# A change to a kernel

A Trainium2 kernel in Tile for eight cores. Each change is traced through the code before it is run; then its result is given, and at the end why.

## The inputs

From the reference program:

~~~python
kernel_name = 'mk_adj_resnorm_d4_adj_r2_d38b7b'
~~~

The reference program's inputs, by name, type and shape, before any split over the cores:

~~~text
x: bfloat16 [4096, 128]
adj: bfloat16 [4096, 4096]
L0_gnn_W1: bfloat16 [128, 128]
L0_gnn_b1: bfloat16 [128]
L0_gnn_W2: bfloat16 [128, 128]
L0_gnn_b2: bfloat16 [128]
L1_gnn_Wq: bfloat16 [128, 128]
L1_gnn_bq: bfloat16 [128]
L1_gnn_Wk: bfloat16 [128, 128]
L1_gnn_bk: bfloat16 [128]
L1_gnn_Wv: bfloat16 [128, 128]
L1_gnn_bv: bfloat16 [128]
L1_gnn_Ws: bfloat16 [128, 128]
L1_gnn_bs: bfloat16 [128]
L1_gnn_Wb: bfloat16 [384, 1]
L2_gnn_W: bfloat16 [128, 128]
L2_gnn_b: bfloat16 [128]
L3_gnn_d_list: bfloat16 [3, 4096]
L3_gnn_weight: bfloat16 [128, 128]
L3_gnn_filt: bfloat16 [3, 4096]
L3_gnn_bias: bfloat16 [128]
~~~

## The kernel

This version passes the check below. Parts that the changes do not touch are left out, as marked.

~~~python
from contextlib import ExitStack
from concourse import mybir
import concourse.bass as bass
from concourse.masks import make_identity
AF = mybir.ActivationFunctionType
OP = mybir.AluOpType
bf = mybir.dt.bfloat16
f32 = mybir.dt.float32
f16 = mybir.dt.float16
u32 = mybir.dt.uint32
i32 = mybir.dt.int32
AX = mybir.AxisListType
ALL = ("core_a", "core_b", "hbm")
GRP = [list(range(8))]
NS = 96
# ... lines 16 to 22 left out
def kernel(tc, ins, outs):
# ... lines 24 to 26 left out
    V, S, G, T = nc.vector, nc.scalar, nc.gpsimd, nc.tensor
    out = outs[0]
    def bcast(ap1, p=128):
        return ap1.unsqueeze(0).to_broadcast([p, ap1.shape[0]])
    def U(r, it):
        return (it // 2) * 16 + r * 2 + it % 2
    with ExitStack() as es0:
        P = es0.enter_context(tc.sbuf_pool(name="per", bufs=1))
        W = es0.enter_context(tc.sbuf_pool(name="wk", bufs=2))
        PA = es0.enter_context(tc.psum_pool(name="pa", bufs=2))
        PB = es0.enter_context(tc.psum_pool(name="pb", bufs=4))
        def big(dt=f32):
# ... lines 39 to 44 stand in the diff
                        for k, (d, s) in enumerate(pairs)]
                for k, (d, s) in enumerate(pairs):
                    cc.wait_inc(cc.sems[k], incs[k], acquire=[d])
        E = es0.enter_context(tc.sbuf_pool(name="early", bufs=1))
        an = [E.tile([128, 4096], bf, name=f"an{t}", tag=f"an{t}") for t in range(4)]
        av = [a[:].rearrange("p (r c f) -> p r f c", r=8, f=4) for a in an]
        Ar = A[:, :].rearrange("(p t) j -> t p j", t=4)
        pid = nc.scalar.partition_id()
        xl = P.tile([128, 4, 128], bf, name="xl")
        nc.scalar.dma_start(out=xl[:], in_=x[bass.ds(pid * 512, 512), :].rearrange("(p t) d -> p t d", t=4))
        for t in range(4):
            for g in range(2):
                nc.sync.dma_start(out=an[t][:, g * 2048:(g + 1) * 2048], in_=Ar[t, :, g * 2048:(g + 1) * 2048])
        def loadw(name):
# ... lines 59 to 64 stand in the diff
        for k, n in enumerate(("L0_gnn_b1", "L1_gnn_bk")):
            nc.sync.dma_start(out=cb[:, k:k + 1], in_=ins[n][:].unsqueeze(1))
        rb = P.tile([128, 7, 128], bf, name="rb")
        for k, n in enumerate(("L0_gnn_b2", "L1_gnn_bv", "L1_gnn_bs", "L2_gnn_b", "L3_gnn_bias", "L1_gnn_bq", "L1_gnn_bk")):
# ... lines 69 to 75 stand in the diff
        make_identity(nc, idf[:])
        idb = P.tile([128, 128], bf, name="idb")
        V.tensor_copy(idb[:], idf[:])
        idh = P.tile([128, 128], f16, name="idh")
        V.tensor_copy(idh[:], idf[:])
        onef = P.tile([128, 128], f32, name="onef")
# ... lines 82 to 90 stand in the diff
        iob = P.tile([128, 128], bf, name="iob")
# ... lines 92 to 130 stand in the diff
        for it in range(4):
# ... lines 132 to 137 stand in the diff
                for hf in range(2):
                    for n in range(16):
                        T.matmul(ps[hf][:, 0:256], lhsT=ys[c][:, n // 2, (n % 2) * 128:(n % 2) * 128 + 128],
# ... lines 141 to 149 stand in the diff
        V.tensor_copy(b1f[:], cb[:])
        zl = P.tile([128, 512], f16, name="zl", tag="h1")
        z2 = P.tile([128, 512], f32, name="z2", tag="gC")
        zd = P.tile([128, 512], f16, name="zd", tag="h2")
        sql = P.tile([64, 512], f16, name="sql", tag="h3")
        def zpost(hf, ps):
            sl = slice(hf * 256, (hf + 1) * 256)
            u1 = W.tile([128, 256], f16, name="u1", tag="t5")
            S.copy(u1[:], ps)
            pz = sm()
            T.matmul(pz[:, 0:256], lhsT=W1[:], rhs=u1[:], start=True, stop=True)
            zt = W.tile([128, 256], f32, name="zt", tag="t1")
# ... lines 162 to 196 stand in the diff
                    for h in range(2):
                        o = pt[:, h * 512:(h + 1) * 512]
# ... lines 199 to 278 stand in the diff
        kt = P.tile([128, 512], bf, name="kt", tag="h4")
# ... lines 280 to 285 stand in the diff
            u2 = W.tile([128, 256], bf, name="u2", tag="t5")
            S.copy(u2[:], ps)
            po = sm()
            pre = W.tile([128, 2, 128], f32, name="pre")
            for k in range(2):
# ... lines 291 to 297 stand in the diff
            S.copy(x1t[:, sl], pt[:, 0:256])
            pk = sm()
            T.matmul(pk[:, 0:256], lhsT=Wk[:], rhs=x1t[:, sl], start=True, stop=True)
            V.tensor_scalar(kt[:, sl], pk[:, 0:256], b1f[:, 1:2], None, OP.add)
# ... lines 302 to 409 stand in the diff
        kna = P.tile([128, 8, 4], f32, name="kna")
        exchange([(kna[:], nrm[:, 1, :])])
        V.tensor_reduce(nrm[:, 1, :], kna[:].rearrange("p r h -> p h r"), axis=AX.X, op=OP.max)
        pn = sm()
        for k in range(2):
            T.transpose(pn[0:4, k * 128:(k + 1) * 128], nrm[:, k, :], idf[:])
        m2 = P.tile([4, 2], f32, name="m2")
        V.tensor_reduce(m2[:], pn[0:4, 0:256].rearrange("p (k c) -> p k c", k=2), axis=AX.X, op=OP.max)
        V.tensor_mul(m2[:, 0:1], m2[:, 0:1], m2[:, 1:2])
        T.transpose(pn[0:1, 256:260], m2[:, 0:1], idf[0:4, 0:4])
        bd = P.tile([1, 4], f32, name="bd")
        V.tensor_scalar(bd[:], pn[0:1, 256:260], QK_BOUND * QK_BOUND, None, OP.is_le)
        bm = P.tile([1, 2], f32, name="bm")
        V.tensor_reduce(bm[:, 0:1], bd[:], axis=AX.X, op=OP.min)
# ... lines 424 to 480 stand in the diff
            V.tensor_add(tot[:], acc[hf][:, 0:264].rearrange("p (a c) -> p a c", a=8),
                         pvd[:, hf * 2:hf * 2 + 2, :, :].rearrange("p a h c -> p (a h) c"))
            dn = W.tile([128, 8], f32, name="dn")
            V.tensor_scalar(dn[:], tot[:, :, 32], 0.0, None, OP.is_equal)
            V.tensor_add(dn[:], dn[:], tot[:, :, 32])
            V.reciprocal(dn[:], dn[:])
            for k in range(2):
                V.tensor_mul(ob[:, hf * 2 + k, :].rearrange("p (c h) -> p h c", h=4), tot[:, k * 4:k * 4 + 4, 0:32],
# ... lines 489 to 493 left out
        x2 = P.tile([128, 4, 128], f32, name="x2", tag="gB")
        x2b = P.tile([128, 4, 128], bf, name="x2b", tag="h1")
        x3 = P.tile([128, 4, 128], f32, name="x3", tag="gC")
        x3b = P.tile([128, 4, 128], bf, name="x3b", tag="h4")
        n1 = P.tile([128, 4, 128], bf, name="n1", tag="h2")
        vs = P.tile([128, 4, 128], bf, name="vs", tag="h3")
        x4 = P.tile([128, 4, 128], bf, name="x4", tag="h0")
        blx = P.tile([128, 4], f32, name="blx")
        for it in range(4):
            tm = W.tile([128, 128], f32, name="tmg")
            V.tensor_tensor_reduce(tm[:], xr[:, it, :], wbx[:], 1.0, 0.0, OP.mult, OP.add, blx[:, it:it + 1])
        for hf in range(2):
            tl = slice(hf * 2, hf * 2 + 2)
            blo = W.tile([128, 2], f32, name="blo")
            for k in range(2):
                tm = W.tile([128, 128], f32, name="tmg")
                V.tensor_tensor_reduce(tm[:], ob[:, hf * 2 + k, :], wbo[:], 1.0, 0.0, OP.mult, OP.add, blo[:, k:k + 1])
# ... lines 511 to 516 stand in the diff
            V.tensor_sub(df[:], xr[:, tl, :], ob[:, tl, :])
            sm1 = W.tile([128, 2, 128], f32, name="sm1", tag="t2")
            V.tensor_add(sm1[:], ob[:, tl, :], x1[:, tl, :])
# ... lines 520 to 560 stand in the diff
        amul(xchg(x3b), l3a)
        V.tensor_add(x3[:], x3[:], rb[:, 4:5, :].to_broadcast([128, 4, 128]))
        def l3b(hf, ps):
            tl = slice(hf * 2, hf * 2 + 2)
            uu = W.tile([128, 256], f32, name="uuf", tag="t3")
            S.copy(uu[:], ps)
            po = sm()
            for k in range(2):
# ... lines 569 to 575 stand in the diff
        for c in range(2):
            nc.sync.dma_start(out=ov_[:, :, c * 256:(c + 1) * 256], in_=fin[c][:])
~~~

## The check

Each version is built for the chip and then run in the instruction-level simulator with its race detector on. The run must end, and the outputs must be finite and agree with the reference within bounds. A version can fail by a data race, a semaphore race, a deadlock, NaN or inf, wrong values, a read of memory that it has not written, or a refusal by the build. The simulator fills memory that was never written with NaN and refuses most reads of bytes that still belong to an earlier tile. Tile gives a tile its slot at its first write; tiles of one tag take their slots in the order in which the code first writes them, while other ready work may be reordered; a deadlock over slots is found when the kernel is built. The race detector takes semaphore waits and drains, with what follows from them, as order. Queue order serves between TensorE's matmuls and transposes, except in the row-tile case below; on another engine it does not order a compute instruction's write after an earlier compute instruction's read, whatever the distance. It also counts as data races, when nothing orders them, two engines on one PSUM bank and 32-partition quadrant, reads included; two matmuls from different row tiles of one tiling mode into one bank and quadrant; and two Pool instructions in which different Q7 cores both read or both write the same 16 partitions, the cores being counted from each operand's start partition. A wait on an engine's compute instruction covers its earlier compute instructions. Most reads of SBUF or PSUM bytes last written under another tensor's name are refused, padding included.

## Change 1, to the kernel above

~~~diff
--- before.py
+++ after.py
@@ -39,6 +39,8 @@
             return PA.tile([128, 1024 if dt == f32 else 2048], dt, name="bigps", tag="big")
         def sm(dt=f32):
             return PB.tile([128, 512 if dt == f32 else 1024], dt, name="smps", tag="sm")
+        def rpow(dst, src, mat):
+            G.tensor_tensor(out=dst, in0=src, in1=mat, op=OP.pow)
         def exchange(pairs):
             with tc.collective(replica_groups=GRP, shared_outs=[d for d, _ in pairs], sems=len(pairs)) as cc:
                 incs = [cc.remote_dma_broadcast_einops(d, s, remote_sem=cc.sems[k], repeat="R p f -> S p R f")
@@ -59,6 +61,7 @@
             w = P.tile([128, 128], bf, name=name)
             nc.sync.dma_start(out=w[:], in_=ins[name][:, :])
             return w
+        K = es0.enter_context(tc.sbuf_pool(name="topk", bufs=1))
         W1, W2, Wq, Wk, Wv, Ws, WL2, WL3 = [loadw(n) for n in (
             "L0_gnn_W1", "L0_gnn_W2", "L1_gnn_Wq", "L1_gnn_Wk", "L1_gnn_Wv", "L1_gnn_Ws", "L2_gnn_W", "L3_gnn_weight")]
         cb = P.tile([128, 2], bf, name="cb")
@@ -69,7 +72,7 @@
             nc.sync.dma_start(out=rb[:, k, :], in_=bcast(ins[n][:]))
         wb = P.tile([128, 3, 128], bf, name="wb")
         nc.sync.dma_start(out=wb[:].rearrange("p a b -> p (a b)"), in_=bcast(ins["L1_gnn_Wb"][:, :].rearrange("a b -> (a b)")))
-        dl = P.tile([3, 2, 512], bf, name="dl")
+        dl = P.tile([3, 2, 512], bf, name="dl", tag="xg")
         nc.sync.dma_start(out=dl[:, 0, :], in_=ins["L3_gnn_d_list"][:, :])
         nc.sync.dma_start(out=dl[:, 1, :], in_=ins["L3_gnn_filt"][:, :])
         idf = P.tile([128, 128], f32, name="idf")
@@ -82,9 +85,13 @@
         V.memset(onef[:], 1.0)
         oneb = P.tile([128, 128], bf, name="oneb")
         V.memset(oneb[:], 1.0)
-        eps = P.tile([128, 1], f32, name="eps")
-        V.memset(eps[:], 1e-5)
-        io = P.tile([128, 128], f32, name="io")
+        mhalf = P.tile([128, 4], f32, name="mhalf")
+        V.memset(mhalf[:], -0.5)
+        phalf = P.tile([128, 4], f32, name="phalf")
+        V.memset(phalf[:], 0.5)
+        warm = P.tile([128, 1], f32, name="warm")
+        S.activation(warm[:], onef[:, 0:1], AF.Exp)
+        io = P.tile([128, 128], f32, name="io", tag="oq")
         G.iota(io[:], pattern=[[1, 128]], base=0, channel_multiplier=0, allow_small_or_imprecise_dtypes=True)
         ioc = P.tile([128, 1], f32, name="ioc")
         G.iota(ioc[:], pattern=[[0, 1]], base=0, channel_multiplier=1, allow_small_or_imprecise_dtypes=True)
@@ -92,39 +99,60 @@
         V.tensor_copy(iob[:], io[:])
         upb = P.tile([128, 128], bf, name="upb")
         V.tensor_scalar(upb[:], io[:], ioc[:, 0:1], None, OP.is_gt)
+        iorep = K.tile([128, NS, 32], bf, name="iorep", tag="ts1")
+        V.tensor_copy(iorep[:], iob[:, 0:NS].unsqueeze(2).to_broadcast([128, NS, 32]))
         sqw = P.tile([128, 128], f16, name="sqw")
         V.memset(sqw[:], 0.0)
         V.memset(sqw[0:1, :], -16.0)
         V.memset(sqw[32:33, :], -16.0)
         vt = P.tile([128, 4, 4, 33], bf, name="vt")
         G.memset(vt[:, :, :, 32:33], 1.0)
+        pidv = nc.vector.partition_id()
         at = P.tile([128, 32, 512], bf, name="at")
         rs = P.tile([128, 4], f32, name="rs")
         d1 = P.tile([128, 4], f32, name="d1")
-        lnd = P.tile([128, 4], f32, name="lnd")
         yl = P.tile([128, 4, 128], f16, name="yl", tag="h0")
-        y1 = [W.tile([128, 8, 256], f16, name=f"ex{c}", tag=f"ex{c}") for c in range(2)]
-        for it in range(4):
+        y1 = [W.tile([128, 8, 128], f16, name=f"y1{t}", tag=f"y{t}", bufs=1) for t in range(4)]
+        cns = P.tile([128, 4, 32], f32, name="cns", tag="oh")
+        for it in range(4):
+            isl = slice(it * 128, (it + 1) * 128)
             for g in range(2):
                 pt = big(bf)
                 for b in range(16):
                     ch, r, k = b // 8, g * 4 + (b % 8) // 2, b % 2
                     T.transpose(pt[:, b * 128:(b + 1) * 128], av[it][:, r, 2 * ch + k, :], idb[:])
                 for ch in range(2):
-                    o = at[:, ch * 16 + g * 8:ch * 16 + g * 8 + 8, it * 128:(it + 1) * 128]
+                    o = at[:, ch * 16 + g * 8:ch * 16 + g * 8 + 8, isl]
                     i_ = pt[:, ch * 1024:(ch + 1) * 1024].rearrange("p (k c) -> p k c", k=8)
                     if ch == 0:
                         V.tensor_copy(o, i_)
                     else:
                         S.copy(o, i_)
             pr = sm()
-            for u in range(32):
-                T.matmul(pr[:, 0:1], lhsT=at[:, u, it * 128:(it + 1) * 128], rhs=oneb[:, 0:1], start=u == 0, stop=u == 31)
+            for n in range(32):
+                u = (n // 8 % 2) * 16 + n // 16 * 8 + n % 8
+                T.matmul(pr[:, 0:1], lhsT=at[:, u, isl], rhs=oneb[:, 0:1], start=n == 0, stop=n == 31)
             V.tensor_copy(rs[:, it:it + 1], pr[:, 0:1])
-            S.activation(lnd[:, it:it + 1], rs[:, it:it + 1], AF.Ln)
-            S.activation(d1[:, it:it + 1], lnd[:, it:it + 1], AF.Exp, scale=-0.5)
-            V.tensor_scalar_mul(yl[:, it, :], xl[:, it, :], d1[:, it:it + 1])
-        exchange([(y1[c][:], yl[:, 2 * c:2 * c + 2, :].rearrange("p k d -> p (k d)")) for c in range(2)])
+            rpow(d1[:, it:it + 1], rs[:, it:it + 1], mhalf[:, 0:1])
+            S.mul(yl[:, it, :], xl[:, it, :], d1[:, it:it + 1])
+            exchange([(y1[it][:], yl[:, it, :])])
+        for it in range(4):
+            isl = slice(it * 128, (it + 1) * 128)
+            for g in range(2):
+                mt = K.tile([128, 16, 128], bf, name=f"mt{it}{g}", tag=f"za{g}")
+                V.tensor_scalar(mt[:], at[:, g * 16:(g + 1) * 16, isl], 0.0, None, OP.not_equal)
+                pc = sm()
+                for k in range(16):
+                    T.matmul(pc[:, k:k + 1], lhsT=mt[:, k, :], rhs=oneb[:, 0:1], start=True, stop=True)
+                V.tensor_copy(cns[:, it, g * 16:(g + 1) * 16], pc[:, 0:16])
+        dsc = P.tile([3, 512], f32, name="dsc", tag="oht")
+        V.tensor_mul(dsc[:], dl[:, 0, :], dl[:, 0, :])
+        V.tensor_mul(dsc[:], dsc[:], dl[:, 1, :])
+        psc = sm()
+        for it in range(4):
+            T.matmul(psc[:, it:it + 1], lhsT=dsc[:].rearrange("j (p t) -> j t p", t=4)[:, it, :], rhs=onef[0:3, 0:1], start=True, stop=True)
+        scl = P.tile([128, 4], f32, name="scl")
+        V.tensor_copy(scl[:], psc[:, 0:4])
         pd = sm()
         dg = P.tile([128, 4, 128], f32, name="dg", tag="gA")
         dbc = P.tile([128, 512], f32, name="dbc", tag="gB")
@@ -132,6 +160,17 @@
             V.tensor_scalar_mul(dg[:, it, :], idf[:], d1[:, it:it + 1])
             T.matmul(pd[:, it * 128:(it + 1) * 128], lhsT=onef[:], rhs=dg[:, it, :], start=True, stop=True)
         S.copy(dbc[:], pd[:])
+        def amul4(ys, extra, post):
+            ps = [sm(), sm()]
+            for t in range(4):
+                for hf in range(2):
+                    for r in range(8):
+                        T.matmul(ps[hf][:, 0:256], lhsT=ys[t][:, r, 0:128], rhs=at[:, U(r, t), hf * 256:(hf + 1) * 256],
+                                 start=t == 0 and r == 0, stop=t == 3 and r == 7 and extra is None)
+                    if t == 3:
+                        if extra is not None:
+                            extra(hf, ps[hf])
+                        post(hf, ps[hf][:, 0:256])
         def amul(ys, post):
             ps = [sm(), sm()]
             for c in range(2):
@@ -141,9 +180,37 @@
                                  rhs=at[:, c * 16 + n, hf * 256:(hf + 1) * 256], start=c == 0 and n == 0, stop=c == 1 and n == 15)
                     if c == 1:
                         post(hf, ps[hf][:, 0:256])
-        K = es0.enter_context(tc.sbuf_pool(name="topk", bufs=1))
+        dv = P.tile([128, 4], f32, name="dv")
+        dnz = P.tile([128, 4], f32, name="dnz")
+        for it in range(4):
+            blk = an[it][:, bass.ds(pidv * 512, 512)].rearrange("p (c f) -> p f c", f=4)[:, it, :]
+            dm = W.tile([128, 128], bf, name="dm", tag="t5")
+            V.tensor_tensor_reduce(dm[:], blk, idb[:], 1.0, 0.0, OP.mult, OP.add, dv[:, it:it + 1])
+            V.tensor_sub(blk, blk, dm[:])
+        V.tensor_scalar(dnz[:], dv[:], 0.0, None, OP.not_equal)
+        for it in range(4):
+            col = cns[:, it, bass.ds(pidv * 2 + U(0, it), 1)]
+            V.tensor_sub(col, col, dnz[:, it:it + 1])
+        fl = P.tile([128, 128], bf, name="fl")
+        V.tensor_scalar(fl[:], cns[:].rearrange("p a b -> p (a b)"), 1.0, None, OP.min)
+        pp = sm()
+        T.matmul(pp[:, 0:128], lhsT=upb[:], rhs=fl[:], start=True, stop=False)
+        for it in range(1, 4):
+            for i2 in range(it):
+                T.matmul(pp[:, it * 32:(it + 1) * 32], lhsT=oneb[:], rhs=fl[:, i2 * 32:(i2 + 1) * 32], start=False, stop=it == 3 and i2 == 2)
+        ptot = sm()
+        for it in range(4):
+            T.matmul(ptot[:, 0:32], lhsT=oneb[:], rhs=fl[:, it * 32:(it + 1) * 32], start=it == 0, stop=it == 3)
+        pos1 = P.tile([128, 128], f32, name="pos1", tag="oq")
+        V.scalar_tensor_tensor(pos1[:], pp[:, 0:128], 1.0, fl[:], OP.add, OP.mult)
+        posm = P.tile([128, 128], bf, name="posm")
+        V.tensor_scalar(posm[:], pos1[:], 256.0, -1.0, OP.min, OP.add)
+        totm = P.tile([128, 1], f32, name="totm")
+        V.tensor_reduce(totm[:], ptot[:, 0:32], axis=AX.X, op=OP.max)
+        sel = [P.tile([128, NS, 32], bf, name=f"sel{it}") for it in range(4)]
+        def mksel(it):
+            V.tensor_tensor(sel[it][:], iorep[:], posm[:, it * 32:(it + 1) * 32].unsqueeze(1).to_broadcast([128, NS, 32]), OP.is_equal)
         sqa = [K.tile([128, 8, 256], f16, name=f"sqa{c}", tag=f"sqa{c}") for c in range(2)]
-        za = [K.tile([128, 8, 256], f16, name=f"za{c}", tag=f"za{c}") for c in range(2)]
         for c in range(2):
             G.memset(sqa[c][64:128, :, :], 0.0)
         b1f = P.tile([128, 2], f32, name="b1f")
@@ -162,35 +229,42 @@
             V.tensor_mul(zt[:], pz[:, 0:256], dbc[:, sl])
             V.tensor_scalar(zt[:], zt[:], b1f[:, 0:1], None, OP.add)
             V.scalar_tensor_tensor(zl[:, sl], zt[:], 0.1, zt[:], OP.mult, OP.max)
-            V.tensor_mul(z2[:, sl], zl[:, sl], zl[:, sl])
+            S.activation(z2[:, sl], zl[:, sl], AF.Square)
             pq = sm()
             T.matmul(pq[0:64, 0:256], lhsT=onef[:, 0:64], rhs=z2[:, sl], start=True, stop=True)
             V.tensor_scalar_mul(sql[:, sl], pq[0:64, 0:256], 1.0 / 16)
             V.scalar_tensor_tensor(sql[32:64, sl], pq[32:64, 0:256], 1.0 / 16, sql[32:64, sl], OP.mult, OP.subtract)
             S.mul(zd[:, sl], zl[:, sl], 2.0)
-        amul(y1, zpost)
+        mksel(0)
+        amul4(y1, None, zpost)
+        za = [K.tile([128, 8, 256], f16, name=f"za{c}", tag=f"za{c}") for c in range(2)]
         pairs = []
         for c in range(2):
             sl = slice(c * 256, (c + 1) * 256)
             pairs += [(za[c][:], zl[:, sl]), (sqa[c][0:64, :, :], sql[:, sl])]
         exchange(pairs)
+        for it in range(1, 4):
+            mksel(it)
         psq = sm()
         for it in range(4):
             T.matmul(psq[:, it:it + 1], lhsT=z2[:, it * 128:(it + 1) * 128], rhs=onef[:, 0:1], start=True, stop=True)
         sqn = P.tile([128, 4], f32, name="sqn")
         V.tensor_copy(sqn[:], psq[:, 0:4])
+        top2 = P.tile([128, 4, 16], f32, name="top2")
         top = P.tile([128, 4, 8], f32, name="top")
         idx = P.tile([128, 4, 8], u32, name="idx")
-        jx = P.tile([128, 4, 8], u32, name="jx")
+        jx = P.tile([128, 4, 4], u32, name="jx")
         xg = P.tile([128, 16, 128], bf, name="xg", tag="xg")
         se = P.tile([128, 4, 4], f32, name="se")
         d2 = P.tile([128, 4], f32, name="d2")
         y2l = P.tile([128, 4, 129], f16, name="y2l")
-        y2 = [P.tile([128, 8, 129], f16, name=f"y2{t}", tag=f"y2{t}") for t in range(4)]
+        y2 = [W.tile([128, 8, 129], f16, name=f"y2{t}", tag=f"y{t}", bufs=1) for t in range(4)]
         ipf = P.tile([128, 4, 4], f32, name="ipf")
         iqf = P.tile([128, 4, 4], f32, name="iqf")
-        for it in range(4):
-            ts_ = K.tile([128, 8, 4, 128], f32, name=f"ts{it}", tag=f"ts{it % 2}")
+        tss = {}
+        def scores(it):
+            ts_ = K.tile([128, 16, 256], f32, name=f"ts{it}", tag=f"ts{it % 2}")
+            tss[it] = ts_
             for c in range(2):
                 for q in range(2):
                     pt = big()
@@ -199,80 +273,122 @@
                         r = q * 4 + h * 2
                         T.matmul(o, lhsT=zd[:, it * 128:(it + 1) * 128], rhs=za[c][:, r:r + 2, :], start=True, stop=False)
                         T.matmul(o, lhsT=sqw[:], rhs=sqa[c][:, r:r + 2, :], start=False, stop=True)
-                    S.copy(ts_[:, q * 4:q * 4 + 4, 2 * c:2 * c + 2, :], pt[:].rearrange("p (r k c) -> p r k c", r=4, k=2))
-            tsf = ts_[:].rearrange("p a b c -> p (a b c)")
-            V.max(top[:, it, :], tsf)
-            V.max_index(idx[:, it, :], top[:, it, :], tsf)
+                    dst = ts_[:, c * 8 + q * 4:c * 8 + q * 4 + 4, :].rearrange("p a b -> p (a b)")
+                    if it == 0 and q == 1:
+                        V.tensor_copy(dst, pt[:])
+                    else:
+                        S.copy(dst, pt[:])
+        def chain(it):
             sv = W.tile([128, 4], f32, name="sv")
             V.tensor_scalar(sv[:], top[:, it, 0:4], sqn[:, it:it + 1], -1.0, OP.subtract, OP.mult)
             V.tensor_scalar(sv[:], sv[:], 0.0, 1e-10, OP.max, OP.add)
             sr = W.tile([128, 4], f32, name="sr")
-            S.activation(sr[:], sv[:], AF.Ln)
-            S.activation(sr[:], sr[:], AF.Exp, scale=0.5)
+            rpow(sr[:], sv[:], phalf[:])
             ss = W.tile([128, 1], f32, name="ss")
             S.activation(se[:, it, :], sr[:], AF.Exp, scale=-0.5, accum_out=ss[:])
-            S.activation(ss[:], ss[:], AF.Ln, bias=rs[:, it:it + 1])
-            S.activation(d2[:, it:it + 1], ss[:], AF.Exp, scale=-0.5)
+            G.tensor_tensor(out=ss[:], in0=ss[:], in1=rs[:, it:it + 1], op=OP.add)
+            rpow(d2[:, it:it + 1], ss[:], mhalf[:, 0:1])
+            S.mul(y2l[:, it, 0:128], xl[:, it, :], d2[:, it:it + 1])
             S.copy(y2l[:, it, 128:129], d2[:, it:it + 1])
-            S.mul(y2l[:, it, 0:128], xl[:, it, :], d2[:, it:it + 1])
-            exchange([(y2[it][:], y2l[:, it, :])])
-            ja, jb, jc = [W.tile([128, 8], u32, name=f"j{n}") for n in "abc"]
-            V.tensor_scalar(ja[:], idx[:, it, :], 127, None, OP.bitwise_and)
-            V.tensor_copy(ipf[:, it, :], ja[:, 0:4])
-            V.tensor_scalar(jb[:], idx[:, it, :], 7, None, OP.logical_shift_right)
-            V.tensor_copy(iqf[:, it, :], jb[:, 0:4])
-            V.tensor_scalar(ja[:], ja[:], 2, None, OP.logical_shift_left)
-            V.tensor_scalar(jb[:], jb[:], 3, None, OP.bitwise_and)
-            V.tensor_scalar(jc[:], idx[:, it, :], 0xE00, None, OP.bitwise_and)
+        def rows(it):
+            ja, jb, jc, jd = [W.tile([128, 4], u32, name=f"j{n}") for n in "abcd"]
+            i4 = idx[:, it, 0:4]
+            V.tensor_scalar(ja[:], i4, 127, 2, OP.bitwise_and, OP.logical_shift_left)
+            V.tensor_scalar(jb[:], i4, 7, 1, OP.logical_shift_right, OP.bitwise_and)
+            V.tensor_scalar(jc[:], i4, 1, 0xE00, OP.logical_shift_left, OP.bitwise_and)
+            V.tensor_scalar(jd[:], i4, 10, 2, OP.logical_shift_right, OP.bitwise_and)
             V.tensor_tensor(ja[:], ja[:], jb[:], OP.bitwise_or)
+            V.tensor_tensor(jc[:], jc[:], jd[:], OP.bitwise_or)
             V.tensor_tensor(jx[:, it, :], ja[:], jc[:], OP.bitwise_or)
             for r in range(4):
                 G.indirect_dma_start(out=xg[:, it * 4 + r, :], out_offset=None, in_=x[:, :],
                                      in_offset=bass.IndirectOffsetOnAxis(ap=jx[:, it, r:r + 1], axis=0))
+            V.tensor_scalar(jb[:], i4, 127, None, OP.bitwise_and)
+            V.tensor_copy(ipf[:, it, :], jb[:])
+            V.tensor_scalar(jd[:], i4, 7, None, OP.logical_shift_right)
+            V.tensor_copy(iqf[:, it, :], jd[:])
         oht = P.tile([128, 16, 128], f16, name="oht", tag="oht")
-        for it in range(4):
+        oq = P.tile([128, 16, 32], f32, name="oq", tag="gA")
+        def onehots(it):
             pt = sm(f16)
             for r in range(4):
-                oh = W.tile([128, 128], f16, name="oh")
+                oh = W.tile([128, 128], f16, name="oh", tag="ohw")
                 V.tensor_scalar(oh[:], iob[:], ipf[:, it, r:r + 1], None, OP.is_equal)
                 T.transpose(pt[:, r * 128:(r + 1) * 128], oh[:], idh[:])
+                V.tensor_scalar(oq[:, it * 4 + r, :], iob[:, 0:32], iqf[:, it, r:r + 1], None, OP.is_equal)
             S.copy(oht[:, it * 4:it * 4 + 4, :], pt[:, 0:512].rearrange("p (k c) -> p k c", k=4))
-        oq = P.tile([128, 16, 32], f32, name="oq", tag="gA")
-        for n in range(16):
-            V.tensor_scalar(oq[:, n, :], iob[:, 0:32], iqf[:, n // 4, n % 4:n % 4 + 1], None, OP.is_equal)
-        d2h = P.tile([128, 8, 4], f16, name="d2h")
+        scores(0)
+        for it in range(4):
+            tsf = tss[it][:].rearrange("p a b -> p (a b)")
+            if it == 0:
+                for c in range(2):
+                    V.max(top2[:, it, c * 8:(c + 1) * 8], tsf[:, c * 2048:(c + 1) * 2048])
+                V.max(top[:, it, :], top2[:, it, :])
+            else:
+                V.max(top[:, it, :], tsf)
+            if it < 3:
+                scores(it + 1)
+            chain(it)
+            exchange([(y2[it][:], y2l[:, it, :])])
+            V.max_index(idx[:, it, :], top[:, it, :], tsf)
+            rows(it)
+            onehots(it)
+        mselh = [P.tile([128, 16, NS], bf, name=f"msel{c}") for c in range(2)]
+        for g in range(8):
+            pm = sm()
+            for k in range(4):
+                u = g * 4 + k
+                ch, r, kk = u // 16, (u % 16) // 2, u % 2
+                for it in range(4):
+                    T.matmul(pm[:, k * NS:(k + 1) * NS], lhsT=av[it][:, r, 2 * ch + kk, :], rhs=sel[it][:, :, u], start=it == 0, stop=it == 3)
+            S.activation(mselh[g // 4][:, g % 4 * 4:g % 4 * 4 + 4, :].rearrange("p a b -> p (a b)"), pm[:, 0:4 * NS], AF.Sign)
+            if g % 4 == 3:
+                mf = mselh[g // 4][:].rearrange("p a b -> p (a b)")
+                S.activation(mf, mf, AF.Square)
+        seltt = [E.tile([NS, 8, 512], bf, name=f"selt{t}", tag=f"an{t}") for t in range(4)]
+        for u2 in range(16):
+            pt = sm(bf)
+            for n in range(8):
+                u, it = u2 * 2 + n // 4, n % 4
+                T.transpose(pt[0:NS, n * 128:(n + 1) * 128], sel[it][:, :, u], idb[:])
+            S.copy(seltt[u2 // 4][:, u2 % 4 * 2:u2 % 4 * 2 + 2, :].rearrange("p a b -> p (a b)"), pt[0:NS, :])
+        d2h = P.tile([128, 2, 8, 2], f16, name="d2h")
         for t in range(4):
-            V.tensor_copy(d2h[:, :, t], y2[t][:, :, 128])
+            V.tensor_copy(d2h[:, t // 2, :, t % 2], y2[t][:, :, 128])
         pl = sm()
         for n in range(16):
-            T.matmul(pl[:, n * 32:(n + 1) * 32], lhsT=oht[:, n, :], rhs=d2h[:].rearrange("p a b -> p (a b)"), start=True, stop=True)
+            T.matmul(pl[:, n * 32:(n + 1) * 32], lhsT=oht[:, n, :], rhs=d2h[:].rearrange("p a b c -> p (a b c)"), start=True, stop=True)
         V.tensor_mul(oq[:], oq[:], pl[:].rearrange("p (n c) -> p n c", n=16))
         d2g = P.tile([128, 16], f32, name="d2g")
         V.tensor_reduce(d2g[:], oq[:], axis=AX.X, op=OP.add)
         co = P.tile([128, 16], f32, name="co")
         V.tensor_mul(co[:], se[:].rearrange("p a b -> p (a b)"), d2g[:])
-        st = P.tile([128, 4, 128], f16, name="st", tag="h0")
-        for it in range(4):
-            acc = W.tile([128, 128], f32, name="acc")
-            V.tensor_scalar_mul(acc[:], xg[:, it * 4, :], co[:, it * 4:it * 4 + 1])
-            for r in range(1, 4):
-                o = acc[:] if r < 3 else st[:, it, :]
-                V.scalar_tensor_tensor(o, xg[:, it * 4 + r, :], co[:, it * 4 + r:it * 4 + r + 1], acc[:], OP.mult, OP.add)
-        def ln(pre, dsts):
+        dco = P.tile([128, 16, 128], f16, name="dco", tag="oht")
+        for n in range(16):
+            if n % 4 == 3:
+                S.mul(dco[:, n, :], idh[:], co[:, n:n + 1])
+            else:
+                V.tensor_scalar_mul(dco[:, n, :], idh[:], co[:, n:n + 1])
+        def ln(pre, dst, late=None):
             mv = W.tile([128, 2, 2], f32, name="mv")
             for k in range(2):
                 bs = W.tile([128, 6], f32, name="bs")
                 V.bn_stats(bs[:], pre[:, k, :])
                 V.bn_aggr(mv[:, k, :], bs[:])
-            rl = W.tile([128, 2], f32, name="rl")
-            S.activation(rl[:], mv[:, :, 1], AF.Ln, bias=eps[:, 0:1])
+            ve = W.tile([128, 2], f32, name="ve")
+            V.tensor_scalar_add(ve[:], mv[:, :, 1], 1e-5)
             rstd = W.tile([128, 2], f32, name="rstd")
-            S.activation(rstd[:], rl[:], AF.Exp, scale=-0.5)
-            for dst in dsts:
-                for k in range(2):
-                    V.tensor_scalar(dst[:, k, :], pre[:, k, :], mv[:, k, 0:1], rstd[:, k:k + 1], OP.subtract, OP.mult)
+            rpow(rstd[:], ve[:], mhalf[:, 0:2])
+            for d in (dst, late):
+                if d is not None:
+                    for k in range(2):
+                        V.tensor_scalar(d[:, k, :], pre[:, k, :], mv[:, k, 0:1], rstd[:, k:k + 1], OP.subtract, OP.mult)
         xb = P.tile([128, 4, 128], f32, name="xb", tag="gC")
         V.tensor_add(xb[:], xl[:], rb[:, 0:1, :].to_broadcast([128, 4, 128]))
+        rbs = P.tile([128, 7, 128], bf, name="rbs")
+        V.tensor_scalar_mul(rbs[:], rb[:], 1.0 / 128)
+        def bias_mm(ps, k):
+            T.matmul(ps, lhsT=oneb[:], rhs=rbs[:, k, :], start=True, stop=False)
         x1 = P.tile([128, 4, 128], f32, name="x1")
         x1b = P.tile([128, 4, 128], bf, name="x1b", tag="h1")
         x1t = P.tile([128, 512], bf, name="x1t", tag="h2")
@@ -280,6 +396,11 @@
         kn = P.tile([128, 4, 128], bf, name="kn")
         qn = P.tile([128, 4, 128], bf, name="qn")
         xr = P.tile([128, 4, 128], f32, name="xr")
+        def l0extra(hf, ps):
+            for k in range(2):
+                for r in range(4):
+                    n = (hf * 2 + k) * 4 + r
+                    T.matmul(ps[:, k * 128:(k + 1) * 128], lhsT=xg[:, n, :], rhs=dco[:, n, :], start=False, stop=k == 1 and r == 3)
         def l0post(hf, ps):
             sl = slice(hf * 256, (hf + 1) * 256)
             tl = slice(hf * 2, hf * 2 + 2)
@@ -291,7 +412,7 @@
                 it = hf * 2 + k
                 T.matmul(po[:, k * 128:(k + 1) * 128], lhsT=u2[:, k * 128:(k + 1) * 128], rhs=W2[:], start=True, stop=True)
                 V.scalar_tensor_tensor(pre[:, k, :], po[:, k * 128:(k + 1) * 128], d2[:, it:it + 1], xb[:, it, :], OP.mult, OP.add)
-            ln(pre[:], [x1b[:, tl, :], x1[:, tl, :]])
+            ln(pre[:], x1b[:, tl, :], x1[:, tl, :])
             pt = sm(bf)
             for k in range(2):
                 T.transpose(pt[:, k * 128:(k + 1) * 128], x1b[:, hf * 2 + k, :], idb[:])
@@ -302,108 +423,94 @@
             pv = sm()
             for k in range(2):
                 s2 = slice((hf * 2 + k) * 128, (hf * 2 + k + 1) * 128)
-                T.matmul(pv[:, k * 128:(k + 1) * 128], lhsT=x1t[:, s2], rhs=Wv[:], start=True, stop=True)
-                V.tensor_add(vt[:, hf * 2 + k, :, 0:32], pv[:, k * 128:(k + 1) * 128].rearrange("p (h c) -> p h c", h=4),
-                             rb[:, 1, :].rearrange("p (h c) -> p h c", h=4))
-        ps2 = [sm(), sm()]
-        for t in range(4):
-            for hf in range(2):
-                for r in range(8):
-                    T.matmul(ps2[hf][:, 0:256], lhsT=y2[t][:, r, 0:128], rhs=at[:, U(r, t), hf * 256:(hf + 1) * 256],
-                             start=t == 0 and r == 0, stop=False)
-        for hf in range(2):
-            for k in range(2):
-                T.matmul(ps2[hf][:, k * 128:(k + 1) * 128], lhsT=st[:, hf * 2 + k, :], rhs=idh[:], start=False, stop=k == 1)
-            l0post(hf, ps2[hf][:, 0:256])
-        ka = [W.tile([128, 8, 256], bf, name=f"ka{c}", tag=f"ex{c}") for c in range(2)]
-        va = [P.tile([128, 8, 264], bf, name=f"va{c}") for c in range(2)]
+                bias_mm(pv[:, k * 128:(k + 1) * 128], 1)
+                T.matmul(pv[:, k * 128:(k + 1) * 128], lhsT=x1t[:, s2], rhs=Wv[:], start=False, stop=True)
+            S.copy(vt[:, tl, :, 0:32], pv[:, 0:256].rearrange("p (k h c) -> p k h c", k=2, h=4))
+        amul4(y2, l0extra, l0post)
+        ka = [K.tile([128, 8, 256], bf, name=f"ka{c}", tag=f"za{c}") for c in range(2)]
+        va = [K.tile([128, 8, 264], bf, name=f"va{c}", tag=f"sqa{c}") for c in range(2)]
         pairs = []
         for c in range(2):
             pairs += [(ka[c][:], kt[:, c * 256:(c + 1) * 256]), (va[c][:], vt[:, 2 * c:2 * c + 2, :, :].rearrange("p a h c -> p (a h c)"))]
         exchange(pairs)
-        pk, pq, px = sm(), sm(), sm()
-        for it in range(4):
-            sl = slice(it * 128, (it + 1) * 128)
-            T.matmul(pq[:, sl], lhsT=x1t[:, sl], rhs=Wq[:], start=True, stop=True)
-        for it in range(4):
-            sl = slice(it * 128, (it + 1) * 128)
-            T.matmul(pk[:, sl], lhsT=x1t[:, sl], rhs=Wk[:], start=True, stop=True)
-        for it in range(4):
-            sl = slice(it * 128, (it + 1) * 128)
-            T.matmul(px[:, sl], lhsT=x1t[:, sl], rhs=Ws[:], start=True, stop=True)
-        def badd(o, p, k):
-            V.tensor_add(o[:], p[:].rearrange("p (t c) -> p t c", t=4), rb[:, k:k + 1, :].to_broadcast([128, 4, 128]))
-        qf = P.tile([128, 4, 128], f32, name="qf", tag="gB")
-        badd(qf, pq, 5)
-        S.mul(qn[:], qf[:], 32.0 ** -0.5)
-        badd(kn, pk, 6)
-        badd(xr, px, 2)
-        pidv = nc.vector.partition_id()
-        cnt = sm()
-        for it in range(4):
-            for g in range(4):
-                mt = W.tile([128, 8, 128], bf, name="mt")
-                V.tensor_scalar(mt[:], at[:, g * 8:(g + 1) * 8, it * 128:(it + 1) * 128], 0.0, None, OP.not_equal)
-                for k in range(8):
-                    c = it * 32 + g * 8 + k
-                    T.matmul(cnt[:, c:c + 1], lhsT=mt[:, k, :], rhs=oneb[:, 0:1], start=True, stop=True)
-        cns = P.tile([128, 4, 32], f32, name="cns")
-        V.tensor_copy(cns[:].rearrange("p a b -> p (a b)"), cnt[:, 0:128])
-        dv = P.tile([128, 4], f32, name="dv")
-        dnz = P.tile([128, 4], f32, name="dnz")
-        for it in range(4):
-            blk = an[it][:, bass.ds(pidv * 512, 512)].rearrange("p (c f) -> p f c", f=4)[:, it, :]
-            dm = W.tile([128, 128], bf, name="dm")
-            V.tensor_tensor_reduce(dm[:], blk, idb[:], 1.0, 0.0, OP.mult, OP.add, dv[:, it:it + 1])
-            V.tensor_sub(blk, blk, dm[:])
-        V.tensor_scalar(dnz[:], dv[:], 0.0, None, OP.not_equal)
-        for it in range(4):
-            col = cns[:, it, bass.ds(pidv * 2 + U(0, it), 1)]
-            V.tensor_sub(col, col, dnz[:, it:it + 1])
-        fl = P.tile([128, 128], bf, name="fl")
-        V.tensor_scalar(fl[:], cns[:].rearrange("p a b -> p (a b)"), 1.0, None, OP.min)
-        pp = sm()
-        T.matmul(pp[:, 0:128], lhsT=upb[:], rhs=fl[:], start=True, stop=False)
-        for it in range(1, 4):
-            for i2 in range(it):
-                T.matmul(pp[:, it * 32:(it + 1) * 32], lhsT=oneb[:], rhs=fl[:, i2 * 32:(i2 + 1) * 32], start=False, stop=it == 3 and i2 == 2)
-        ptot = sm()
-        for it in range(4):
-            T.matmul(ptot[:, 0:32], lhsT=oneb[:], rhs=fl[:, it * 32:(it + 1) * 32], start=it == 0, stop=it == 3)
-        posm = P.tile([128, 128], f32, name="posm")
-        V.scalar_tensor_tensor(posm[:], pp[:, 0:128], 1.0, fl[:], OP.add, OP.mult)
-        V.tensor_scalar(posm[:], posm[:], -1.0, None, OP.add)
-        totm = P.tile([128, 1], f32, name="totm")
-        V.tensor_reduce(totm[:], ptot[:, 0:32], axis=AX.X, op=OP.max)
-        selh = [K.tile([128, 2, 32, NS], bf, name=f"sel{c}", tag=f"ts{c}") for c in range(2)]
-        sel = [selh[it // 2][:, it % 2, :, :] for it in range(4)]
-        for it in range(4):
-            for u in range(32):
-                eng = G if it == 3 else V
-                eng.tensor_scalar(sel[it][:, u, :], iob[:, 0:NS], posm[:, it * 32 + u:it * 32 + u + 1], None, OP.is_equal)
-        mselh = [K.tile([128, 16, NS], bf, name=f"msel{c}", tag=f"za{c}") for c in range(2)]
+        def proj(w, k):
+            ps = sm()
+            for it in range(4):
+                sl = slice(it * 128, (it + 1) * 128)
+                bias_mm(ps[:, sl], k)
+                T.matmul(ps[:, sl], lhsT=x1t[:, sl], rhs=w[:], start=False, stop=True)
+            return ps[:].rearrange("p (t c) -> p t c", t=4)
+        S.mul(qn[:], proj(Wq, 5), 32.0 ** -0.5)
+        qs = K.tile([128, 8, 4 * NS], bf, name="qs", tag="ts0")
         for g in range(8):
-            pm = sm()
+            pq = sm()
+            for it in range(4):
+                T.matmul(pq[:, 0:4 * NS].rearrange("p (k s) -> p k s", k=4), lhsT=qn[:, it, :],
+                         rhs=sel[it][:, :, g * 4:g * 4 + 4].rearrange("p s k -> p k s"), start=it == 0, stop=it == 3)
+            if g % 2:
+                V.tensor_copy(qs[:, g, :], pq[:, 0:4 * NS])
+            else:
+                S.copy(qs[:, g, :], pq[:, 0:4 * NS])
+        acc = [sm(), sm()]
+        pbs = {}
+        def att_scores(g):
+            pb = P.tile([128, 4, 4, NS], bf, name=f"pb{g}", tag=("xg", "oht")[g % 2])
+            pbs[g] = pb
+            scs = [big(), big()]
             for k in range(4):
                 u = g * 4 + k
-                ch, r, kk = u // 16, (u % 16) // 2, u % 2
-                for it in range(4):
-                    T.matmul(pm[:, k * NS:(k + 1) * NS], lhsT=av[it][:, r, 2 * ch + kk, :], rhs=sel[it][:, u, :], start=it == 0, stop=it == 3)
-            sg = W.tile([128, 4 * NS], bf, name="sg", tag="t1")
-            S.activation(sg[:], pm[:, 0:4 * NS], AF.Sign)
-            S.activation(mselh[g // 4][:, g % 4 * 4:g % 4 * 4 + 4, :].rearrange("p a b -> p (a b)"), sg[:], AF.Square)
-        seltt = [E.tile([NS, 8, 512], bf, name=f"selt{t}", tag=f"an{t}") for t in range(4)]
-        for u2 in range(16):
-            pt = sm(bf)
-            for n in range(8):
-                u, it = u2 * 2 + n // 4, n % 4
-                T.transpose(pt[0:NS, n * 128:(n + 1) * 128], sel[it][:, u, :], idb[:])
-            eng = S.copy if u2 % 4 else V.tensor_copy
-            eng(seltt[u2 // 4][:, u2 % 4 * 2:u2 % 4 * 2 + 2, :].rearrange("p a b -> p (a b)"), pt[0:NS, :])
-        sq1 = P.tile([128, 4, 4, 32], f32, name="sq1", tag="y20")
+                c, n = u // 16, u % 16
+                for h in range(4):
+                    hs = slice(h * 32, (h + 1) * 32)
+                    b = (h % 2) * 512 + k * NS
+                    T.matmul(scs[h // 2][:, b:b + NS], lhsT=ka[c][hs, n // 2, (n % 2) * 128:(n % 2) * 128 + 128],
+                             rhs=qs[hs, g, k * NS:(k + 1) * NS], start=True, stop=True)
+            for hp in range(2):
+                eb = W.tile([128, 2, 4 * NS], bf, name=f"eb{g}{hp}", tag=f"y{hp + g % 2 * 2}", bufs=1)
+                S.activation(eb[:], scs[hp][:].rearrange("p (h c) -> p h c", h=2)[:, :, 0:4 * NS], AF.Exp)
+                V.tensor_mul(pb[:, hp * 2:hp * 2 + 2, :, :].rearrange("p h k s -> p h (k s)"), eb[:],
+                             mselh[g // 4][:, g % 4 * 4:g % 4 * 4 + 4, :].rearrange("p k s -> p (k s)").unsqueeze(1).to_broadcast([128, 2, 4 * NS]))
+        def att_values(g):
+            pb = pbs[g]
+            for k2 in range(2):
+                po = sm()
+                for k in range(2):
+                    u = g * 4 + k2 * 2 + k
+                    c, n = u // 16, u % 16
+                    for h in range(4):
+                        T.matmul(po[0:NS, k * 132 + h * 33:k * 132 + h * 33 + 33], lhsT=pb[:, h, k2 * 2 + k, :],
+                                 rhs=va[c][:, n // 2, (n % 2) * 132 + h * 33:(n % 2) * 132 + h * 33 + 33], start=True, stop=True)
+                ov = W.tile([NS, 264], bf, name="ov")
+                if k2:
+                    V.tensor_copy(ov[:], po[0:NS, 0:264])
+                else:
+                    S.copy(ov[:], po[0:NS, 0:264])
+                for k in range(2):
+                    u = g * 4 + k2 * 2 + k
+                    for it in range(4):
+                        T.matmul(acc[it // 2][:, (it % 2) * 132:(it % 2) * 132 + 132], lhsT=seltt[u // 8][:, u % 8, it * 128:(it + 1) * 128],
+                                 rhs=ov[:, k * 132:(k + 1) * 132], start=u == 0 and it % 2 == 0, stop=u == 31 and it % 2 == 1,
+                                 skip_group_check=True)
+        att_scores(0)
+        for g in range(8):
+            if g < 7:
+                att_scores(g + 1)
+            att_values(g)
+        V.tensor_copy(kn[:], proj(Wk, 6))
+        S.copy(xr[:], proj(Ws, 2))
+        qk = K.tile([128, 4, 4, 32], f32, name="qk", tag="ts1")
+        V.tensor_mul(qk[:].rearrange("p a h c -> p (a h c)"), qn[:].rearrange("p a b -> p (a b)"), kn[:].rearrange("p a b -> p (a b)"))
+        sd = P.tile([128, 4, 4], f32, name="sd")
+        V.tensor_reduce(sd[:].rearrange("p a h -> p (a h)"), qk[:].rearrange("p a h c -> p (a h) c"), axis=AX.X, op=OP.add)
+        S.activation(sd[:], sd[:], AF.Exp)
+        V.tensor_mul(sd[:], sd[:], dnz[:].unsqueeze(2).to_broadcast([128, 4, 4]))
+        pvd = P.tile([128, 4, 4, 33], f32, name="pvd", tag="gA")
+        V.tensor_mul(pvd[:].rearrange("p a h c -> p (a h) c"), vt[:].rearrange("p a h c -> p (a h) c"),
+                     sd[:].rearrange("p a h -> p (a h)").unsqueeze(2).to_broadcast([128, 16, 33]))
         nrm = P.tile([128, 2, 4], f32, name="nrm")
         for k, srct in enumerate((qn, kn)):
             tq = W.tile([128, 16], f32, name="tq")
+            sq1 = K.tile([128, 4, 4, 32], f32, name=f"sq1{k}", tag="ts1")
             V.tensor_mul(sq1[:].rearrange("p a h c -> p (a h c)"), srct[:].rearrange("p a b -> p (a b)"), srct[:].rearrange("p a b -> p (a b)"))
             V.tensor_reduce(tq[:], sq1[:].rearrange("p a h c -> p (a h) c"), axis=AX.X, op=OP.add)
             V.tensor_reduce(nrm[:, k, :], tq[:].rearrange("p (a h) -> p h a", a=4), axis=AX.X, op=OP.max)
@@ -424,57 +531,6 @@
         V.tensor_scalar(bm[:, 1:2], totm[0:1, :], float(NS), None, OP.is_le)
         fi = P.tile([1, 1], i32, name="fi")
         V.tensor_mul(fi[:], bm[:, 0:1], bm[:, 1:2])
-        qk = P.tile([128, 4, 4, 32], f32, name="qk", tag="y21")
-        V.tensor_mul(qk[:].rearrange("p a h c -> p (a h c)"), qn[:].rearrange("p a b -> p (a b)"), kn[:].rearrange("p a b -> p (a b)"))
-        sd = P.tile([128, 4, 4], f32, name="sd")
-        V.tensor_reduce(sd[:].rearrange("p a h -> p (a h)"), qk[:].rearrange("p a h c -> p (a h) c"), axis=AX.X, op=OP.add)
-        S.activation(sd[:], sd[:], AF.Exp)
-        V.tensor_mul(sd[:], sd[:], dnz[:].unsqueeze(2).to_broadcast([128, 4, 4]))
-        pvd = P.tile([128, 4, 4, 33], f32, name="pvd", tag="gA")
-        V.tensor_mul(pvd[:].rearrange("p a h c -> p (a h) c"), vt[:].rearrange("p a h c -> p (a h) c"),
-                     sd[:].rearrange("p a h -> p (a h)").unsqueeze(2).to_broadcast([128, 16, 33]))
-        qsh = [K.tile([128, 4, 4 * NS], bf, name=f"qs{c}", tag=f"sqa{c}") for c in range(2)]
-        for g in range(8):
-            pq = sm()
-            for it in range(4):
-                T.matmul(pq[:, 0:4 * NS], lhsT=qn[:, it, :], rhs=sel[it][:, g * 4:g * 4 + 4, :], start=it == 0, stop=it == 3)
-            if g % 2:
-                V.tensor_copy(qsh[g // 4][:, g % 4, :], pq[:, 0:4 * NS])
-            else:
-                S.copy(qsh[g // 4][:, g % 4, :], pq[:, 0:4 * NS])
-        acc = [sm(), sm()]
-        for g in range(8):
-            pb = P.tile([128, 4, 4, NS], bf, name=f"pb{g}", tag=("xg", "oht")[g % 2])
-            scs = [big(), big()]
-            for k in range(4):
-                u = g * 4 + k
-                c, n = u // 16, u % 16
-                for h in range(4):
-                    hs = slice(h * 32, (h + 1) * 32)
-                    b = (h % 2) * 512 + k * NS
-                    T.matmul(scs[h // 2][:, b:b + NS], lhsT=ka[c][hs, n // 2, (n % 2) * 128:(n % 2) * 128 + 128],
-                             rhs=qsh[g // 4][hs, g % 4, k * NS:(k + 1) * NS], start=True, stop=True)
-            for hp in range(2):
-                eb = P.tile([128, 2, 4 * NS], bf, name=f"eb{g}{hp}", tag=f"y2{2 + hp}")
-                S.activation(eb[:], scs[hp][:].rearrange("p (h c) -> p h c", h=2)[:, :, 0:4 * NS], AF.Exp)
-                V.tensor_mul(pb[:, hp * 2:hp * 2 + 2, :, :].rearrange("p h k s -> p h (k s)"), eb[:],
-                             mselh[g // 4][:, g % 4 * 4:g % 4 * 4 + 4, :].rearrange("p k s -> p (k s)").unsqueeze(1).to_broadcast([128, 2, 4 * NS]))
-            for k2 in range(2):
-                po = sm()
-                for k in range(2):
-                    u = g * 4 + k2 * 2 + k
-                    c, n = u // 16, u % 16
-                    for h in range(4):
-                        T.matmul(po[0:NS, k * 132 + h * 33:k * 132 + h * 33 + 33], lhsT=pb[:, h, k2 * 2 + k, :],
-                                 rhs=va[c][:, n // 2, (n % 2) * 132 + h * 33:(n % 2) * 132 + h * 33 + 33], start=True, stop=True)
-                ov = W.tile([NS, 264], bf, name="ov")
-                V.tensor_copy(ov[:], po[0:NS, 0:264])
-                for k in range(2):
-                    u = g * 4 + k2 * 2 + k
-                    for it in range(4):
-                        T.matmul(acc[it // 2][:, (it % 2) * 132:(it % 2) * 132 + 132], lhsT=seltt[u // 8][:, u % 8, it * 128:(it + 1) * 128],
-                                 rhs=ov[:, k * 132:(k + 1) * 132], start=u == 0 and it % 2 == 0, stop=u == 31 and it % 2 == 1,
-                                 skip_group_check=True)
         ob = P.tile([128, 4, 128], f32, name="ob", tag="gE")
         for hf in range(2):
             tot = W.tile([128, 8, 33], f32, name="tot", tag="t3")
@@ -511,6 +567,8 @@
             V.tensor_add(blo[:], blo[:], blx[:, tl])
             be = W.tile([128, 2], f32, name="be")
             S.activation(be[:], blo[:], AF.Exp, scale=-1.0)
+            if hf == 1:
+                S.activation(warm[:], be[:, 0:1], AF.Silu)
             V.tensor_scalar_add(be[:], be[:], 1.0)
             V.reciprocal(be[:], be[:])
             df = W.tile([128, 2, 128], f32, name="df", tag="t1")
@@ -520,41 +578,35 @@
             pre = W.tile([128, 2, 128], f32, name="pre")
             for k in range(2):
                 V.scalar_tensor_tensor(pre[:, k, :], df[:, k, :], be[:, k:k + 1], sm1[:, k, :], OP.mult, OP.add)
-            ln(pre[:], [x2b[:, tl, :], x2[:, tl, :]])
+            ln(pre[:], x2b[:, tl, :], x2[:, tl, :])
+        nx = [0]
         def xchg(loc):
-            ys = [W.tile([128, 8, 256], bf, name=f"ex{c}", tag=f"ex{c}") for c in range(2)]
+            nx[0] += 1
+            ys = [K.tile([128, 8, 256], bf, name=f"ex{nx[0]}{c}", tag=f"{('sqa', 'za')[nx[0] % 2]}{c}") for c in range(2)]
             exchange([(ys[c][:], loc[:, 2 * c:2 * c + 2, :].rearrange("p k d -> p (k d)")) for c in range(2)])
             return ys
-        def wmul(ps, w, hf):
+        def wmul(ps, w, bias=None):
             uu = W.tile([128, 256], bf, name="uu", tag="t5")
             S.copy(uu[:], ps)
             po = sm()
             for k in range(2):
-                T.matmul(po[:, k * 128:(k + 1) * 128], lhsT=uu[:, k * 128:(k + 1) * 128], rhs=w[:], start=True, stop=True)
+                if bias is not None:
+                    bias_mm(po[:, k * 128:(k + 1) * 128], bias)
+                T.matmul(po[:, k * 128:(k + 1) * 128], lhsT=uu[:, k * 128:(k + 1) * 128], rhs=w[:], start=bias is None, stop=True)
             return po[:, 0:256].rearrange("p (k c) -> p k c", k=2)
         def swish(po, dst):
-            hh = W.tile([128, 2, 128], f32, name="hh", tag="t3")
-            V.tensor_add(hh[:], po, rb[:, 3:4, :].to_broadcast([128, 2, 128]))
-            S.activation(dst, hh[:], AF.Silu)
-        amul(xchg(x2b), lambda hf, ps: swish(wmul(ps, WL2, hf), n1[:, hf * 2:hf * 2 + 2, :]))
+            S.activation(dst, po, AF.Silu)
+        amul(xchg(x2b), lambda hf, ps: swish(wmul(ps, WL2, 3), n1[:, hf * 2:hf * 2 + 2, :]))
         def l2b(hf, ps):
             tl = slice(hf * 2, hf * 2 + 2)
             n2 = W.tile([128, 2, 128], f32, name="n2", tag="t2")
-            swish(wmul(ps, WL2, hf), n2[:])
+            swish(wmul(ps, WL2, 3), n2[:])
             pre = W.tile([128, 2, 128], f32, name="pre")
             V.tensor_add(pre[:], n2[:], x2[:, tl, :])
-            ln(pre[:], [x3b[:, tl, :], x3[:, tl, :]])
+            ln(pre[:], x3b[:, tl, :], x3[:, tl, :])
         amul(xchg(n1), l2b)
-        dsc = P.tile([3, 512], f32, name="dsc", tag="gE")
-        V.tensor_mul(dsc[:], dl[:, 0, :], dl[:, 0, :])
-        V.tensor_mul(dsc[:], dsc[:], dl[:, 1, :])
-        psc = sm()
-        for it in range(4):
-            T.matmul(psc[:, it:it + 1], lhsT=dsc[:].rearrange("j (p t) -> j t p", t=4)[:, it, :], rhs=onef[0:3, 0:1], start=True, stop=True)
-        scl = P.tile([128, 4], f32, name="scl")
-        V.tensor_copy(scl[:], psc[:, 0:4])
         def l3a(hf, ps):
-            po = wmul(ps, WL3, hf)
+            po = wmul(ps, WL3)
             for k in range(2):
                 it = hf * 2 + k
                 V.tensor_scalar_mul(vs[:, it, :], po[:, k, :], scl[:, it:it + 1])
@@ -569,7 +621,7 @@
                 T.transpose(po[:, k * 128:(k + 1) * 128], uu[:, k * 128:(k + 1) * 128], idf[:])
             pre = W.tile([128, 2, 128], f32, name="pre")
             V.tensor_add(pre[:], po[:, 0:256].rearrange("p (k c) -> p k c", k=2), x3[:, tl, :])
-            ln(pre[:], [x4[:, tl, :]])
+            ln(pre[:], x4[:, tl, :])
         amul(xchg(vs), l3b)
         fin = xchg(x4)
         ov_ = out[:, :].rearrange("(r p f) d -> p r (f d)", r=8, f=4)
~~~

### Trace

1. The hunks, in order.
- `rpow` added: a Pool `tensor_tensor` with `OP.pow`.
- Pool `K` opened earlier.
- `dl` takes tag "xg".
- `eps` and `lnd` go; `mhalf`, `phalf`, `warm` come; `io` takes tag "oq".
- `iorep` (K, "ts1") added, `pidv` moved up; `y1` becomes four W tiles "y0" to "y3", exchanged one by one.
- Counts `cns` move up with `mt` in "za0/1"; `dsc` goes to "oht".
- `amul4` added; diagonal removal, `posm` (now bf16) and `sel` (now `[128, NS, 32]` in P) move up; `za` is created later.
- Scores get layout `[16, 256]`; `top2`, new index arithmetic, `d2h` reordered, `dco` replaces `st`.
- `ln` uses `rpow`; biases enter by matmul with `rbs`.
- `ka`/`va` in "za"/"sqa", `qs` in "ts0", attention pipelined by one group, `eb` in the y tags, `sq1`/`qk` in "ts1".
- `warm` Silu; exchanges alternate between "za" and "sqa".

2. Does any `rpow` or new Pool add touch PSUM, which Pool cannot access? Operands: `rs` is copied out of `pr` by `V.tensor_copy`; `sv` and `ss` are W tiles; `ve` is written by `V.tensor_scalar_add`. All lie in SBUF. Widths agree: `[128,1]`, `[128,4]` with `phalf[:]`, `[128,2]` with `mhalf[:, 0:2]`. Bases: `sv` has `OP.max` with 0 and then adds 1e-10; `ve` is a variance plus 1e-5; `ss` is a sum of exponentials plus `rs`. `rs` went through a logarithm and -0.5 before, the same domain. The Trainium skill does not say whether Pool accepts `pow`; that stays a residue.

3. Pool cores: the new Pool operands all start at partition 0, so core k stays on its own 16 partitions. The one offset case, `G.memset(sqa[c][64:128...])`, counts its cores from partition 64, so it needs an order against Pool operands that start at partition 0 and write the same 16 partitions, whatever bytes they share; that order is left to Tile.

4. Tag chains in P, first writes in code order.
"xg": `dl` (last read at the `dsc` multiplies), `xg` (last read in `l0extra`), `pb0`, `pb2`...
"oht": `dsc`, `oht` (last read by the `pl` matmuls), `dco` (written after `co`, which needs `pl`), `pb1`...
"oq": `io` (read for `iob`, `upb`), `pos1`.
"gA": `dg`, `oq`, `pvd`. "h2": `zd` (read through `scores(3)`), `x1t` (read through `proj(Ws, 2)`), `n1`.
Every predecessor's last reader precedes its successor's first writer.

5. Tag chains in K. "ts1": `iorep` is read by `mksel(0)` and by `mksel(1..3)`, printed before `scores(0)`; `ts1` comes with `scores(1)`, then `ts3`, `qk`, `sq10`, `sq11`. "ts0": `ts0`, `ts2`, `qs`. In the top-k loop, trip 0 issues `scores(1)` and then `max_index` on ts0; trip 1 issues `scores(2)`, which needs slot ts0 after that; trip 3 issues none by `if it < 3`.
"za": `mt` four times per tag pair in sequence, `za`, `ka`, then exchanges 1, 3, 5 by `nx[0] % 2`. "sqa": `sqa`, `va`, exchanges 2, 4. Exchange 1 follows the last `ka` read. No cycle.

6. y tags with bufs=1: `y1[t]` is last read in `amul4(y1, ...)`, `y2[t]` is written by exchange afterwards and read for `d2h` and in `amul4(y2, ...)`; `eb` comes next. `eb` tag is `y{hp + g % 2 * 2}`: g=0 uses y0, y1; g=1 y2, y3; g=7 y2, y3. Remote writes into a reused y slot go through the kernel's `tc.collective` with `shared_outs`; its ordering is not printed beyond `wait_inc(..., acquire=[d])`.

7. PSUM slots. PA is 2 tiles of 2 banks, PB 4 of 1 bank. In `amul4`, `ps[0]`, `ps[1]` plus `pz`, `pq` fill 4; `ps[0]` is freed by `S.copy(u1[:], ps)` before further need. In `l0post` `pk` needs a fifth slot, but `S.copy(u2[:], ps)` has already released one. Attention: two `acc` are held and `po` rotates through two; `proj(Wk, 6)` and `proj(Ws, 2)` use the same two. With `att_scores(g + 1)` before `att_values(g)`, pb tags alternate: `att_scores(2)` follows `att_values(0)`, its slot's reader; the last trip g=7 adds no scores.

8. Do bias groups clear each other? `bias_mm` has start=True and the next matmul on the same columns stop=True; the following `start` clears bits of a finished group, and the skill's PSUM page says data is kept. `l0extra` only accumulates, with its stop at `k == 1 and r == 3`. Bias sum: 128 × rb/128, exact scaling in bf16.

9. Row tiles: head h uses partitions 32h and writes `scs[h // 2]` at column `(h % 2) * 512`; each f32 bank is 512 columns, so each head has its own bank. Closed.

10. Index arithmetic. Score position is c·2048 + r·256 + k·128 + p. Example c=1, r=5, k=1, p=3: 2048+1280+128+3 = 3459. `ja` = 3<<2 = 12. `jb` = (3459>>7)&1 = 27&1 = 1. `jc` = 6918 & 0xE00 = 2560. `jd` = (3459>>10)&2 = 2. Sum 2575; the row is 5·512 + 3·4 + t with t = 2c+k = 3, also 2575. `iqf` = 27 = c·16+r·2+k, and `d2h[:, t // 2, :, t % 2]` flattens the same way.
`top2` holds 8 maxima of each half, so the top 8 of 16 are the global ones.

11. `l0extra`: lhsT `xg[:, n, :]`, rhs diagonal of `co`, giving co[i]·xg[i, d] at [d, i], as `st` with identity did. `amul4` uses `U(r, t)`: (r=0,t=0)→0, (7,3)→16+14+1=31, matching `at`. The reordered `pr` sum: n=0→0, n=8→16, n=31→31, a bijection.

12. `posm`: min(pos1, 256) − 1 is at most 255, exact in bf16; unflagged gives −1, matching no slot. `cns` is fully written before the diagonal correction; `an` is changed only after the transposes into `at` and before `pm` reads `av`. `seltt` reuses "an" after those reads.

13. Space. Changes per partition, 32-byte padding:
P: `sel` +24576, `mselh` +6144, `rbs` +1792, `top2` +256, constants +96; `dl` −2048, `y2` −8320, `va` −8448, `posm` −256, `eps`/`lnd` −64, `jx` −64: +13664.
W: y tags +8320, j tiles +64; `ex` −16384, `mt` −4096, `acc` −1024, `dm` −512: −13632.
K: "sqa" 4096→4224, twice: +256. Net +288 B.
Estimated totals: P about 107648 (with 1024 guessed for unprinted `wbx`, `wbo`), W about 21280, K 32768+8448+8192 = 49408, E 32768: about 211104 against about 208 KiB, the usable size the skill's SBUF page gives. It fits with roughly 1.7 KiB; the left-out lines 489 to 493 could shift that slightly.

14. Remaining. `warm` is written and never consumed. S in-place Square on `mf` follows its own Sign writes, which Tile tracks. In `rows`, `jb` and `jd` are rewritten after the `bitwise_or` reads, also tracked. `proj` hands PSUM to ScalarE and VectorE only. The rearranged `sel` rhs `p s k -> p k s` keeps partitions in dim 0, and the 384 columns fit one bank.

15. No fault is certain. The residues are Pool `pow` and the tight space sum. The riskiest reuse is "ts1" from `iorep` to `ts1`, closed by `mksel(it)` for 1 to 3 standing before `scores(1)`. The forecast is a pass.

Verdict before the run: it passes the check (chance of passing: 82 in 100).

### Result

The version passed the check.

## Why change 1 passed

A near version read memory that it had not written, or went out of bounds:

~~~text
concourse.bass_interp.WorkerFailure: Worker process crashed during simulation: 1 (exit code 1), 2 (exit code 1), 4 (exit code 1), 5 (exit code 1), 7 (exit code 1), 8 (exit code 1)
Worker 1 raised RuntimeError: Attempt to read data for sbuf tensor rb_147 (id: 20) accessed memory that's partially uninitialized
(The other workers' errors are in this exception's `raised`, and on stderr.)
~~~

From that version to this one:

~~~diff
--- before.py
+++ after.py
@@ -68,5 +68,5 @@
         for k, n in enumerate(("L0_gnn_b1", "L1_gnn_bk")):
             nc.sync.dma_start(out=cb[:, k:k + 1], in_=ins[n][:].unsqueeze(1))
-        rb = P.tile([128, 8, 128], bf, name="rb")
+        rb = P.tile([128, 7, 128], bf, name="rb")
         for k, n in enumerate(("L0_gnn_b2", "L1_gnn_bv", "L1_gnn_bs", "L2_gnn_b", "L3_gnn_bias", "L1_gnn_bq", "L1_gnn_bk")):
             nc.sync.dma_start(out=rb[:, k, :], in_=bcast(ins[n][:]))
@@ -386,5 +386,5 @@
         xb = P.tile([128, 4, 128], f32, name="xb", tag="gC")
         V.tensor_add(xb[:], xl[:], rb[:, 0:1, :].to_broadcast([128, 4, 128]))
-        rbs = P.tile([128, 8, 128], bf, name="rbs")
+        rbs = P.tile([128, 7, 128], bf, name="rbs")
         V.tensor_scalar_mul(rbs[:], rb[:], 1.0 / 128)
         def bias_mm(ps, k):
~~~

The change adds a whole-tile read. `V.tensor_scalar_mul(rbs[:], rb[:], 1.0 / 128)` reads every plane of `rb`, so every plane must have been written. `rb = P.tile([128, 7, 128], bf, name="rb")` has seven planes. The loop over seven bias names, from "L0_gnn_b2" to "L1_gnn_bk", fills k = 0 to 6 through `nc.sync.dma_start(out=rb[:, k, :], ...)`. Nothing is left unwritten.

In the near version `rb` and `rbs` had eight planes against the same seven loads. Plane 7 was never written and the multiply read it. The message, "Attempt to read data for sbuf tensor rb_147 ... partially uninitialized", names that tensor. The printed reads by plane, such as `rb[:, 0:1, :]` and `rb[:, 4:5, :]`, would not have touched plane 7; the new whole-tile read does. The rule comes from the check's text and the message: most reads of memory not written are refused, and this multiply's read of `rb` was.

The other new risks hold too: `mksel(it)` for 1 to 3 stands before `scores(0)`, so `iorep` is done with "ts1" before `ts1` is written, and the new index bits for `jx` rebuild the right row of `x`.

The trace in hindsight. The verdict was right, but the trace never tested the access that broke the near version: step 8 checks only the scaling, "128 × rb/128", and not whether each plane of `rb` is loaded. Step 15's "riskiest reuse" is a sound check, yet it is not that access.

Step 10's position recounts to 3459 and both forms of the row to 2575. In step 13 the P deltas sum to 13664 and the net to 288, as stated; the absolute totals include a guess for `wbx` and `wbo`, and step 6 leaves the collective's ordering open.

The pass settles for the build and simulator that Pool `pow` is accepted and that the tiles fit; neither has a chip run.

To carry over. When a change replaces reads of single planes by one read of a whole tile, count the tile's planes against the loads that fill them.
